# A change to a kernel

A Trainium2 kernel in Tile for eight cores. Each change is traced through the code before it is run; then its result is given, and at the end why.

## The inputs

From the reference program:

~~~python
kernel_name = 'mk_seq_postln_d1_jaxref_r8_4a5c0c'
_drawn_inputs = setup_float32
def setup_float32(seed: int=0):
    np.random.seed(seed)
    _w = jnp.asarray
    def _L0_attn_setup():
        import jax, jax.numpy as jnp
        import numpy as np
        B, T, C, NF = (8, 256, 128, 64)
        EPS = 1e-06
        def mmnorm(x):
            return x / (jnp.max(jnp.abs(x), axis=-1, keepdims=True) + EPS)
        def _scanner(y, x, freq_W, freq_b, out_W, out_b):
            z = jnp.concatenate([y, x], axis=-1)
            f = z @ freq_W + freq_b
            z = jnp.concatenate([jnp.sin(f), jnp.cos(f)], -1) @ out_W + out_b
            return mmnorm(z)
        key = jax.random.key(0)
        ks = jax.random.split(key, 8)
        def w(k, shape, fan_in):
            return jax.random.normal(k, shape, jnp.float32) * (1.0 / np.sqrt(fan_in))
        return {'x': jax.random.normal(ks[0], (B, T, C), jnp.float32), 'attn_W': w(ks[1], (C, 2 * C), C), 'attn_b': jnp.zeros((2 * C,), jnp.float32), 'freq_W': w(ks[2], (2 * C, NF), 2 * C), 'freq_b': jnp.zeros((NF,), jnp.float32), 'out_W': w(ks[3], (2 * NF, C), 2 * NF), 'out_b': jnp.zeros((C,), jnp.float32), 'proj_W': w(ks[4], (C, C), C), 'proj_b': jnp.zeros((C,), jnp.float32), 'identity': jax.random.uniform(ks[5], (C,), jnp.float32)}
    _L0_attn_in = _L0_attn_setup()
    def _L0_ffn_setup():
        import jax, jax.numpy as jnp
        import numpy as np
        TOP_K = 2
        key = jax.random.key(0)
        k1, k2, k3, k4 = jax.random.split(key, 4)
        B, S, H, I, E = (2, 256, 128, 512, 8)
        return {'hidden_states': jax.random.normal(k1, (B, S, H), jnp.float32), 'gate_w': jax.random.normal(k2, (E, H), jnp.float32) * 0.02, 'gate_up_proj': jax.random.normal(k3, (E, 2 * I, H), jnp.float32) * 0.02, 'down_proj': jax.random.normal(k4, (E, H, I), jnp.float32) * 0.02}
    _L0_ffn_in = _L0_ffn_setup()
    _d = {'L0_attn_x': _L0_attn_in['x'], 'L0_attn_attn_W': _L0_attn_in['attn_W'], 'L0_attn_attn_b': _L0_attn_in['attn_b'], 'L0_attn_freq_W': _L0_attn_in['freq_W'], 'L0_attn_freq_b': _L0_attn_in['freq_b'], 'L0_attn_out_W': _L0_attn_in['out_W'], 'L0_attn_out_b': _L0_attn_in['out_b'], 'L0_attn_proj_W': _L0_attn_in['proj_W'], 'L0_attn_proj_b': _L0_attn_in['proj_b'], 'L0_attn_identity': _L0_attn_in['identity'], 'L0_ffn_gate_w': _L0_ffn_in['gate_w'], 'L0_ffn_gate_up_proj': _L0_ffn_in['gate_up_proj'], 'L0_ffn_down_proj': _L0_ffn_in['down_proj']}
    _x0 = _d['L0_attn_x']
    _d['L0_attn_x'] = jax.random.normal(jax.random.fold_in(jax.random.key(0), 1), (8, 512, 128), dtype=_x0.dtype)
    del _x0
    return _d
def setup_float32(seed=0):
    import zlib
    import numpy as np
    out = dict(_drawn_inputs(seed))
    spreads = {'L0_attn_attn_b': (0.0, 0.1),
     'L0_attn_freq_b': (0.0, 0.1),
     'L0_attn_out_b': (0.0, 0.1),
     'L0_attn_proj_b': (0.0, 0.1)}
    factors = {'L0_ffn_gate_w': 7.786, 'L0_ffn_gate_up_proj': 6.804, 'L0_ffn_down_proj': 6.815}
    for name, (base, spread) in spreads.items():
        noise = np.random.default_rng([zlib.crc32(name.encode()), seed]).standard_normal(out[name].shape)
        drawn = base * np.exp(spread * noise) if base else spread * noise
        out[name] = jnp.asarray(drawn.astype(out[name].dtype))
    for name, factor in factors.items():
        out[name] = (out[name] * factor).astype(out[name].dtype)
    return out
def setup_inputs():
    return {k: jnp.asarray(v).astype(jnp.bfloat16) for k, v in setup_float32(0).items()}
~~~

## The kernel

This version passes the check below. Lines that stand in the diff are not repeated here, as marked.

~~~python
import math
from contextlib import ExitStack
import concourse.bass as bass
import concourse.tile as tile
from concourse import masks, mybir
from concourse.libnrt import (
    PhysicalAddress,
    get_dma_mask_from_physical,
    logical_to_physical_core_id,
)
A = mybir.AluOpType
F = mybir.ActivationFunctionType
DT = mybir.dt
X = mybir.AxisListType.X
INV2PI = 1.0 / (2.0 * math.pi)
TWO_PI = 6.2831845
MAGIC = 12582912.0
EPS_MM = 1e-6
EPS_LN = 1e-5
C = 128
T = 512
# ... lines 22 to 27 stand in the diff
        "L0_attn_x": (ax, None, None),
        "L0_ffn_gate_up_proj": (ax, None, None),
        "L0_ffn_down_proj": (ax, None, None),
    }
def kernel(tc, ins, outs):
    nc = tc.nc
    f32, f16, bf16 = DT.float32, DT.float16, DT.bfloat16
    out = outs[0]
    x_d = ins["L0_attn_x"]
    PE = nc.tensor
    with (
        ExitStack() as stack,
        tc.sbuf_pool(name="cst", bufs=1) as cst,
        tc.sbuf_pool(name="stp", bufs=2) as stp,
        tc.sbuf_pool(name="ffn", bufs=3) as fp,
        tc.psum_pool(name="pA", bufs=3) as pA,
        tc.psum_pool(name="pB", bufs=3) as pB,
        tc.psum_pool(name="pC", bufs=2) as pC,
    ):
        ACT, SP = mybir.EngineType.Activation, mybir.EngineType.SP
        x_tok = cst.tile([P, NCH, C], bf16, name="x_tok")
        xv = x_d[0].rearrange("(c p) d -> p c d", p=P)
        nc.sync.dma_start(out=x_tok[:, 0:2], in_=xv[:, 0:2])
        aW = cst.tile([P, 2 * C], bf16, name="aW")
        nc.scalar.dma_start(out=aW[:], in_=ins["L0_attn_attn_W"][:, :])
        nc.sync.dma_start(out=x_tok[:, 2:4], in_=xv[:, 2:4])
        oW = cst.tile([P, C], bf16, name="oW")
        nc.scalar.dma_start(out=oW[:], in_=ins["L0_attn_out_W"][:, :])
        fW = cst.tile([P, 2, 64], bf16, name="fW")
        nc.sync.dma_start(
            out=fW[:], in_=ins["L0_attn_freq_W"][:, :].rearrange("(a p) f -> p a f", p=P)
        )
        ab = cst.tile([P, 2], bf16, name="ab")
        nc.gpsimd.dma_start(
            out=ab[:], in_=ins["L0_attn_attn_b"][:].rearrange("(a p) -> p a", p=P)
        )
        zcol = cst.tile([P, 2], bf16, name="zcol")
        nc.gpsimd.dma_start(out=zcol[:, 0:1], in_=ins["L0_attn_out_b"][:].unsqueeze(1))
        nc.gpsimd.dma_start(out=zcol[:, 1:2], in_=ins["L0_attn_identity"][:].unsqueeze(1))
        fbrow = cst.tile([P, 64], bf16, name="fbrow")
        nc.vector.memset(fbrow[:], 0.0)
        nc.sync.dma_start(out=fbrow[0:1, :], in_=ins["L0_attn_freq_b"][:].unsqueeze(0))
        nc.scalar.dma_start(out=fbrow[32:33, :], in_=ins["L0_attn_freq_b"][:].unsqueeze(0))
        browb = cst.tile([1, C], bf16, name="browb")
        nc.sync.dma_start(out=browb[:], in_=ins["L0_attn_out_b"][:].unsqueeze(0))
        gup_n = cst.tile([P, 2, 4 * C], bf16, name="gup_n")
        nc.sync.dma_start(
            out=gup_n[:],
            in_=ins["L0_ffn_gate_up_proj"][0].rearrange("(s p j) h -> p s (j h)", s=2, p=P),
        )
        dn_n = cst.tile([P, 4 * P], bf16, name="dn_n")
# ... lines 79 to 87 stand in the diff
        masks.make_identity(nc, id16[:])
        idb = cst.tile([P, P], bf16, name="idb")
        nc.vector.tensor_copy(out=idb[:], in_=id16[:])
# ... lines 91 to 96 stand in the diff
        warm = cst.tile([P, 1], f32, name="warm")
        nc.scalar.activation(warm[:], nhalf[:], F.Silu)
        one0 = cst.tile([P, P], f16, name="one0")
        nc.vector.memset(one0[:], 0.0)
        nc.vector.memset(one0[0:1, :], 1.0)
        fones = cst.tile([P, 2 * P], f16, name="fones")
        nc.vector.memset(fones[:], 0.0)
        nc.vector.memset(fones[0:1, :], 1.0)
        nc.vector.memset(fones[32:33, :], 1.0)
        nc.vector.memset(fones[64:65, 0:P], 1.0)
        zl = cst.tile([P, P], f16, name="zl")
        nc.vector.memset(zl[:], 0.0)
        brow = cst.tile([P, 256], f16, name="brow")
        nc.vector.memset(brow[:], 0.0)
        fbl = cst.tile([P, 2, 64], f16, name="fbl")
        nc.vector.memset(fbl[:], 0.0)
        recv = [cst.tile([P, E - 1, 2, C], bf16, name=f"recv{h}") for h in range(2)]
        for h in range(2):
            nc.gpsimd.memset(recv[h][:], 0.0)
        wT = cst.tile([P, E, 12, P], bf16, name="wT")
        wd = cst.tile([P, 2, 2, 64], f16, name="wd")
        for h in range(2):
            nc.vector.tensor_scalar(
                out=wd[:, :, h, :], in0=fW[:], scalar1=INV2PI, scalar2=None, op0=A.mult
            )
        wab = cst.tile([P, 2, 64], f16, name="wab")
        nc.vector.tensor_copy(out=wab[:], in_=wd[:, :, 0, :])
        wabf = wab[:].rearrange("p a f -> p (a f)")
        abf = cst.tile([P, 2], f32, name="abf")
        nc.vector.tensor_copy(out=abf[:], in_=ab[:])
        nc.vector.tensor_copy(out=zl[:, 0:1], in_=zcol[:, 0:1])
        nc.vector.tensor_copy(out=zl[:, 64:65], in_=zcol[:, 1:2])
        xT = cst.tile([P, T], bf16, name="xT")
        qT = cst.tile([P, T], f16, name="qT")
        for h in range(2):
            hs = slice(h * 256, h * 256 + 256)
            xT_ps = pC.tile([P, 256], bf16, name=f"xT_ps{h}", tag="c")
            for c in range(2):
                PE.transpose(xT_ps[:, c * P : (c + 1) * P], x_tok[:, h * 2 + c, :], idb[:])
            nc.vector.tensor_copy(out=xT[:, hs], in_=xT_ps[:])
            q_ps = pB.tile([P, 256], f32, name=f"q_ps{h}", tag="f")
            PE.matmul(q_ps[:], aW[:, 0:C], xT[:, hs], start=True, stop=True)
            nc.scalar.activation(qT[:, hs], q_ps[:], F.Identity, bias=abf[:, 0:1])
        b_ps = pA.tile([P, P], f32, name="b_ps", tag="zu")
        PE.matmul(b_ps[:], zl[:], wabf, start=True, stop=True)
        fbf = cst.tile([P, 2, 64], f32, name="fbf")
        for h in range(2):
            nc.vector.tensor_scalar(
                out=fbf[:, h, :], in0=fbrow[:], scalar1=INV2PI, scalar2=0.25 * h,
                op0=A.mult, op1=A.add,
            )
        fbh = cst.tile([P, 2, 64], f16, name="fbh")
        nc.vector.tensor_copy(out=fbh[:], in_=fbf[:])
        nc.vector.tensor_copy(out=fbl[0:1], in_=fbh[0:1])
        nc.vector.tensor_sub(out=fbl[32:33], in0=fbf[32:33], in1=fbh[32:33])
        nc.vector.tensor_copy(
            out=fbl[64:65], in_=b_ps[64:65, 0:64].unsqueeze(1).broadcast_to([1, 2, 64])
        )
        fblf = fbl[:].rearrange("p a f -> p (a f)")
        nc.vector.tensor_copy(out=brow[0:1, 0:C], in_=browb[:])
        nc.vector.tensor_copy(out=brow[0:1, C:256], in_=b_ps[0:1, :])
        oWT_ps = pC.tile([P, P], bf16, name="oWT_ps", tag="c")
        PE.transpose(oWT_ps[:], oW[:], idb[:])
        oWT = cst.tile([P, P], f16, name="oWT")
        nc.vector.tensor_copy(out=oWT[:], in_=oWT_ps[:])
        rzu = cst.tile([P, 256], f16, name="rzu")
        nc.vector.tensor_copy(out=rzu[:, 0:C], in_=oW[:])
        m_ps = pC.tile([P, P], f32, name="m_ps", tag="c")
        PE.matmul(m_ps[:], oWT[:], wabf, start=True, stop=True)
        nc.vector.tensor_copy(out=rzu[:, C:256], in_=m_ps[:])
        vT = cst.tile([P, T], f32, name="vT")
# ... lines 168 to 200 stand in the diff
                shared_outs=[wT[:], recv[0][:], recv[1][:]], sems=3,
# ... lines 202 to 209 stand in the diff
                me = int(arm) % 128
                near, far, fmask = [], [], 0
                for r in range(8):
                    ph = phys(arm, r)
                    pa = PhysicalAddress.from_phys(ph, node_id=arm.node_id_4)
                    d = bass.Dst(wT[:, rank], rid=pa.rid, pnc=pa.pnc, write_sem=wsem.sem)
                    mk = get_dma_mask_from_physical(me, ph) if r != rank else 0xFFFF
                    if mk == 0xFFFF:
                        near.append(d)
                    else:
                        far.append(d)
                        fmask |= mk
                cc.remote_dma_fused(
                    [
                        bass.RemoteDMATransfer(dma_engine_mask=fmask, src=bass.Src(wmine[:]), dsts=far),
                        bass.RemoteDMATransfer(dma_engine_mask=0xFFFF & ~fmask, src=bass.Src(wmine[:]), dsts=near),
# ... lines 226 to 383 stand in the diff
                        y[:, b], hh[:, j2].rearrange("k (p b) -> k b p", b=2)[:, b, :],
# ... lines 385 to 405 stand in the diff
                pa = PhysicalAddress.from_phys(root, node_id=arm.node_id_4)
                if rank == 0:
                    total = sum(
                        bin(get_dma_mask_from_physical(phys(arm, r), root)).count("1") for r in range(1, 8)
                    )
                    cc.wait_inc(hsem[h], total, acquire=[recv[h][:]])
                else:
                    cc.remote_dma(
                        recv[h][:, rank - 1], o_sb[h][:], remote_sem=hsem[h], pid=pa.pnc, routing_id=pa.rid,
# ... lines 415 to 433 stand in the diff
~~~

## The check

Each version is built for the chip and then run in the instruction-level simulator with its race detector on. The run must end, and the outputs must be finite and agree with the reference within bounds. A version can fail by a data race, a semaphore race, a deadlock, NaN or inf, wrong values, a read of memory that it has not written, or a refusal by the build. The simulator fills memory that was never written with NaN and refuses most reads of bytes that still belong to an earlier tile. Tile gives a tile its slot at its first write; tiles of one tag take their slots in the order in which the code first writes them, while other ready work may be reordered; a deadlock over slots is found when the kernel is built.

## Change 1, to the kernel above

~~~diff
--- before.py
+++ after.py
@@ -22,6 +22,72 @@
 NCH = 4
 E = 8
 P = 128
+class Order:
+    POST = {"pe": 196, "dve": 150, "act": 190, "pool": 75}
+    SELF = {"pe": 0, "dve": 125, "act": 150, "pool": 75}
+    def __init__(self, bufs):
+        self.ops, self.bufs = [], bufs
+        self.writer, self.readers = {}, {}
+    def add(self, eng, occ, prio, fn, r=(), w=(), alloc=None, lag=0, post=0):
+        o = dict(eng=eng, occ=occ, prio=prio, fn=fn, deps=set(), alloc=alloc, i=len(self.ops),
+                 toks=set(r) | set(w), lag=lag, post=post, start=None)
+        for t in r:
+            if t in self.writer:
+                o["deps"].add(self.writer[t])
+        for t in w:
+            if t in self.writer:
+                o["deps"].add(self.writer[t])
+            o["deps"].update(self.readers.get(t, ()))
+        for t in r:
+            self.readers.setdefault(t, []).append(o["i"])
+        for t in w:
+            self.writer[t] = o["i"]
+            self.readers[t] = []
+        o["deps"].discard(o["i"])
+        self.ops.append(o)
+    def end(self, d, eng):
+        d = self.ops[d]
+        return d["start"] + d["occ"] + (self.SELF if d["eng"] == eng else self.POST)[d["eng"]] + d["post"]
+    def run(self):
+        users = {}
+        for o in self.ops:
+            for t in o["toks"]:
+                users.setdefault(t, []).append(o["i"])
+        held = {p: [] for p in self.bufs}
+        free = {}
+        todo = list(self.ops)
+        order = []
+        while todo:
+            best = None
+            for o in todo:
+                if any(self.ops[d]["start"] is None for d in o["deps"]):
+                    continue
+                t = max([self.end(d, o["eng"]) for d in o["deps"]], default=0)
+                if o["alloc"]:
+                    pool, tok = o["alloc"]
+                    h = held[pool]
+                    if len(h) >= self.bufs[pool]:
+                        us = users[h[-self.bufs[pool]]]
+                        if any(self.ops[u]["start"] is None for u in us):
+                            continue
+                        t = max([t] + [self.end(u, o["eng"]) for u in us])
+                t = max(t, free.get(o["eng"], 0))
+                key = (t + o["lag"], o["prio"], o["i"])
+                if best is None or key < best[0]:
+                    best = (key, t, o)
+            assert best is not None
+            _, t, o = best
+            o["start"] = t
+            free[o["eng"]] = t + o["occ"]
+            if o["alloc"]:
+                held[o["alloc"][0]].append(o["alloc"][1])
+            todo.remove(o)
+            order.append(o)
+        order.sort(key=lambda o: (o["start"], o["i"]))
+        self.order = order
+    def issue(self):
+        for o in self.order:
+            o["fn"]()
 def input_shard_spec():
     ax = ("core_a", "core_b", "hbm")
     return {
@@ -79,9 +145,8 @@
         nc.sync.dma_start(out=dn_n[:], in_=ins["L0_ffn_down_proj"][0])
         pW = cst.tile([P, C], bf16, name="pW")
         nc.sync.dma_start(out=pW[:], in_=ins["L0_attn_proj_W"][:, :])
-        pbrow = cst.tile([P, C], bf16, name="pbrow")
-        nc.vector.memset(pbrow[:], 0.0)
-        nc.sync.dma_start(out=pbrow[0:1, :], in_=ins["L0_attn_proj_b"][:].unsqueeze(0))
+        pbc = cst.tile([P, 1], bf16, name="pbc")
+        nc.sync.dma_start(out=pbc[:], in_=ins["L0_attn_proj_b"][:].unsqueeze(1))
         gw = cst.tile([E, C], bf16, name="gw")
         nc.sync.dma_start(out=gw[:], in_=ins["L0_ffn_gate_w"][:, :])
         id16 = cst.tile([P, P], f16, name="id16")
@@ -91,6 +156,10 @@
         nid16 = cst.tile([P, P], f16, name="nid16")
         nc.vector.tensor_scalar(
             out=nid16[:], in0=id16[:], scalar1=-1.0, scalar2=None, op0=A.mult
+        )
+        jc = cst.tile([P, P], f16, name="jc")
+        nc.vector.tensor_scalar(
+            out=jc[:], in0=id16[:], scalar1=-1.0 / C, scalar2=None, op0=A.add
         )
         nhalf = cst.tile([P, 1], f32, name="nhalf")
         nc.vector.memset(nhalf[:], -0.5)
@@ -168,33 +237,8 @@
         xpb = cst.tile([P, NCH, C], f32, name="xpb")
         gwT = cst.tile([P, E], bf16, name="gwT")
         wmine = cst.tile([P, 12, P], bf16, name="wmine")
-        def prep_w(g):
-            ps = pC.tile([P, 4, P], bf16, name=f"tw{g}", tag="c")
-            for j in range(4):
-                if g < 2:
-                    src = gup_n[:, g, j * C : (j + 1) * C]
-                else:
-                    src = dn_n[:].rearrange("p (i j) -> p j i", j=4)[:, j, :]
-                PE.transpose(ps[:, j, :], src, idb[:])
-            nc.scalar.copy(
-                out=wmine[:, g * 4 : g * 4 + 4].rearrange("p j i -> p (j i)"),
-                in_=ps[:].rearrange("p j i -> p (j i)"),
-            )
-        def prep_v(h):
-            hs = slice(h * 256, h * 256 + 256)
-            v_ps = pC.tile([P, 256], f32, name=f"v_ps{h}", tag="c")
-            PE.matmul(v_ps[:], aW[:, C : 2 * C], xT[:, hs], start=True, stop=True)
-            nc.scalar.activation(vT[:, hs], v_ps[:], F.Identity, bias=abf[:, 1:2])
-        def prep_x(h):
-            xp = pC.tile([P, 2, C], f32, name=f"xp{h}", tag="c")
-            for c in range(2):
-                PE.matmul(xp[:, c], idb[:], x_tok[:, h * 2 + c, :], start=(c == 0), stop=False, skip_group_check=True)
-                PE.matmul(xp[:, c], one0[:], pbrow[:], start=False, stop=True, skip_group_check=True)
-            nc.scalar.copy(out=xpb[:, h * 2 : h * 2 + 2], in_=xp[:])
-        def prep_g():
-            gwT_ps = pC.tile([P, E], bf16, name="gwT_ps", tag="c")
-            PE.transpose(gwT_ps[:], gw[:], idb[0:E, 0:E])
-            nc.scalar.copy(out=gwT[:], in_=gwT_ps[:])
+        def phys(arm, r):
+            return logical_to_physical_core_id(arm.logical - arm.logical % 8 + r, arm.node_id_4, trn_type="TRN2")
         cc = stack.enter_context(
             tc.collective(
                 replica_groups=[list(range(8))],
@@ -202,8 +246,31 @@
             )
         )
         wsem, *hsem = cc.sems
-        def phys(arm, r):
-            return logical_to_physical_core_id(arm.logical - arm.logical % 8 + r, arm.node_id_4, trn_type="TRN2")
+        S = Order({"A": 3, "B": 3, "C": 2})
+        t = {}
+        def psum(key, pool, shape, dtype=f32):
+            p, tag = {"A": (pA, "zu"), "B": (pB, "f"), "C": (pC, "c")}[pool]
+            t[key] = p.tile(shape, dtype, name="_".join(map(str, key)), tag=tag)
+            return t[key]
+        def sb(key, shape, dtype=f32, tag=None, pool=None):
+            t[key] = (pool or fp).tile(shape, dtype, name="_".join(map(str, key)), tag=tag or str(key[0]))
+            return t[key]
+        MM = lambda n: n * 0.515
+        def w_pe(g):
+            ps = psum(("tw", g), "C", [P, 4, P], bf16 if g < 2 else f32)
+            for j in range(4):
+                if g < 2:
+                    PE.transpose(ps[:, j, :], gup_n[:, g, j * C : (j + 1) * C], idb[:])
+                else:
+                    PE.matmul(
+                        ps[:, j, :], dn_n[:].rearrange("p (i j) -> p j i", j=4)[:, j, :], jc[:],
+                        start=(j == 0), stop=True, skip_group_check=True,
+                    )
+        def w_act(g, h):
+            nc.scalar.copy(
+                out=wmine[:, g * 4 + 2 * h : g * 4 + 2 * h + 2].rearrange("p j i -> p (j i)"),
+                in_=t["tw", g][:, 2 * h : 2 * h + 2].rearrange("p j i -> p (j i)"),
+            )
         def share_w():
             for arm in tc.SwitchCoreId([mybir.EngineType.Pool], n=256):
                 rank = arm.logical % 8
@@ -226,158 +293,232 @@
                     ]
                 )
             cc.wait_inc(wsem, 64, acquire=[wT[:]])
-        prep = [
-            None, lambda: prep_w(0), lambda: prep_w(1), lambda: prep_w(2), share_w,
-            lambda: prep_v(0), lambda: prep_v(1), prep_g, lambda: prep_x(0), lambda: prep_x(1),
-        ]
+        for g in range(3):
+            S.add("pe", 264, 12, lambda g=g: w_pe(g), w=[("tw", g)], alloc=("C", ("tw", g)), lag=200)
+            for h in range(2):
+                S.add("act", 264, 12, lambda g=g, h=h: w_act(g, h), r=[("tw", g)], w=[("wm", g, h)], lag=100)
+        S.add("pool", 400, 12, share_w, r=[("wm", g, h) for g in range(3) for h in range(2)], w=[("wT",)], post=6000)
+        def v_pe(h):
+            v_ps = psum(("v_ps", h), "C", [P, 256])
+            PE.matmul(v_ps[:], aW[:, C : 2 * C], xT[:, h * 256 : h * 256 + 256], start=True, stop=True)
+        def x_pe(h):
+            xp = psum(("xp", h), "C", [P, 2, C])
+            for c in range(2):
+                PE.matmul(xp[:, c], xT[:, (2 * h + c) * P : (2 * h + c + 1) * P], jc[:], start=(c == 0), stop=False, skip_group_check=True)
+                PE.matmul(xp[:, c], pbm[:], jc[:], start=False, stop=True, skip_group_check=True)
+        pbm = cst.tile([P, P], f16, name="pbm")
+        pbf = cst.tile([P, 1], f32, name="pbf")
+        pWT = cst.tile([P, C], f16, name="pWT")
+        pWc = cst.tile([P, C], f16, name="pWc")
+        def pbm_dve():
+            nc.vector.tensor_copy(out=pbf[:], in_=pbc[:])
+            nc.vector.tensor_scalar(out=pbm[:], in0=id16[:], scalar1=0.0, scalar2=pbf[:], op0=A.mult, op1=A.add)
+        def p1_pe():
+            PE.transpose(psum(("p1",), "C", [P, C], bf16)[:], pW[:], idb[:])
+        def p2_pe():
+            PE.matmul(psum(("p2",), "C", [P, C])[:], pWT[:], jc[:], start=True, stop=True)
+        def g_pe():
+            PE.transpose(psum(("gwp",), "C", [P, E], bf16)[:], gw[:], idb[0:E, 0:E])
+        for h in range(2):
+            S.add("pe", 132, 30, lambda h=h: v_pe(h), w=[("v_ps", h)], alloc=("C", ("v_ps", h)), lag=200)
+            S.add("act", 358, 30, lambda h=h: nc.scalar.activation(
+                vT[:, h * 256 : h * 256 + 256], t["v_ps", h][:], F.Identity, bias=abf[:, 1:2]),
+                r=[("v_ps", h)], w=[("vT", h)], lag=100)
+        S.add("dve", 260, 31, pbm_dve, w=[("pbm",)], lag=100)
+        for h in range(2):
+            S.add("pe", 264, 40, lambda h=h: x_pe(h), r=[("pbm",)], w=[("xp", h)], alloc=("C", ("xp", h)), lag=200)
+            S.add("act", 264, 40, lambda h=h: nc.scalar.copy(out=xpb[:, h * 2 : h * 2 + 2], in_=t["xp", h][:]),
+                r=[("xp", h)], w=[("xpb", h)], lag=100)
+        S.add("pe", 66, 50, p1_pe, w=[("p1",)], alloc=("C", ("p1",)), lag=200)
+        S.add("act", 158, 50, lambda: nc.scalar.copy(out=pWT[:], in_=t["p1",][:]), r=[("p1",)], w=[("pWT",)], lag=100)
+        S.add("pe", 66, 50, p2_pe, r=[("pWT",)], w=[("p2",)], alloc=("C", ("p2",)), lag=200)
+        S.add("act", 158, 50, lambda: nc.scalar.copy(out=pWc[:], in_=t["p2",][:]), r=[("p2",)], w=[("pWc",)], lag=100)
+        S.add("pe", 66, 55, g_pe, w=[("gwp",)], alloc=("C", ("gwp",)), lag=200)
+        S.add("act", 90, 55, lambda: nc.scalar.copy(out=gwT[:], in_=t["gwp",][:]), r=[("gwp",)], w=[("gwT",)], lag=100)
         wa2 = wd[:, 0].rearrange("p h f -> p (h f)")
         wb2 = wd[:, 1].rearrange("p h f -> p (h f)")
-        us = [None] * NCH
-        dgs = [None] * NCH
         steps = [1, 2, 4, 8, 16, 32, 64, 128, 256]
-        rl = [None] * NCH
-        scl = [None] * NCH
+        SCALED = (1, 3)
+        ua = lambda k, i: t["u", k, i][:, 0].rearrange("p h f -> p (h f)")
+        ub = lambda k, i: t["u", k, i][:, 1].rearrange("p h f -> p (h f)")
+        rot = lambda k, i: id16 if i in SCALED else t["dg", k, i]
+        def f_bias(k, c, n):
+            f = psum(("f", k, c), "B", [P, P])
+            w = min(n, P)
+            rhs = fones[:, P - w : 2 * P - w] if c * P < n else fones[:, P : 2 * P]
+            PE.matmul(f[:], fblf, rhs, start=True, stop=False, skip_group_check=True)
+        def f_mm(k, c, lo, hi, lhsT, rhs):
+            PE.matmul(t["f", k, c][:, lo:hi], lhsT(), rhs(), start=False, stop=False, skip_group_check=True)
+        def f_sub(k, c):
+            PE.matmul(t["f", k, c][:], nid16[:], t["kk", k, c][:], start=False, stop=True, skip_group_check=True)
+        def d_kk(k, c):
+            kk = sb(("kk", k, c), [P, P], f16, f"kk{c}", stp)
+            nc.vector.tensor_scalar(
+                out=kk[:], in0=t["f", k, c][:], scalar1=MAGIC, scalar2=MAGIC, op0=A.add, op1=A.subtract
+            )
+        def a_sin(k, c):
+            sc = sb(("sc", k, c), [P, P], f16, f"sc{c}", stp)
+            nc.scalar.activation(sc[:], t["f", k, c][:], F.Sin, scale=TWO_PI)
+        def z_bias(k, c, w):
+            zu = psum(("zu", k, c), "A", [P, 256])
+            PE.matmul(zu[:, 0:w], one0[:], brow[:, 0:w], start=True, stop=False, skip_group_check=True)
+        def z_mm(k, c, w):
+            PE.matmul(t["zu", k, c][:, 0:w], t["sc", k, c][:], rzu[:, 0:w], start=False, stop=True, skip_group_check=True)
+        def d_max(k, c):
+            m = sb(("m", k, c), [P, 1], f32, f"m{c}", stp)
+            nc.vector.tensor_reduce(
+                out=m[:], in_=t["zu", k, c][:, 0:C], axis=X, op=A.max, apply_absolute_value=True
+            )
+        def d_me(k, c):
+            me = sb(("me", k, c), [P, 1], f32, f"me{c}", stp)
+            nc.vector.tensor_scalar(out=me[:], in0=t["m", k, c][:], scalar1=EPS_MM, scalar2=None, op0=A.add)
+        def d_r(k, c):
+            nc.vector.reciprocal(sb(("r", k, c), [P, 1], f32, f"r{c}", stp)[:], t["me", k, c][:])
+        def a_u(k, c):
+            u = sb(("u", k, c), [P, 2, 2, 64], f16, f"u{c}", stp)
+            uin = t["zu", k, c][:, C:256].rearrange("p (a f) -> p a f", a=2).unsqueeze(2).broadcast_to([P, 2, 2, 64])
+            if c in SCALED:
+                nc.scalar.activation(u[:], uin, F.Copy, scale=t["r", k, c][:])
+            else:
+                nc.scalar.copy(out=u[:], in_=uin)
+        def d_dg(k, c):
+            dg = sb(("dg", k, c), [P, P], f16, f"dg{c}", stp)
+            nc.vector.tensor_scalar(out=dg[:], in0=id16[:], scalar1=t["r", k, c][:], scalar2=None, op0=A.mult)
         for k, n in enumerate(steps):
             last = k == len(steps) - 1
-            ous, odgs = list(us), list(dgs)
             for c in range(NCH):
-                f = pB.tile([P, P], f32, name=f"f{k}_{c}", tag="f")
-                if c * P < n:
-                    w = min(n, P)
-                    rhs = fones[:, P - w : 2 * P - w]
+                pr = 10 * k + c
+                f = ("f", k, c)
+                S.add("pe", 66, pr + 9, lambda k=k, c=c, n=n: f_bias(k, c, n), w=[f], alloc=("B", f), lag=60)
+                mms = []
+                cs = lambda i: slice(i * P, (i + 1) * P)
+                if k == 0:
+                    lo = 1 if c == 0 else 0
+                    mms.append((0, P, lambda: wb2, lambda c=c: qT[:, cs(c)], []))
+                    mms.append((lo, P, lambda: wa2, lambda c=c, lo=lo: qT[:, c * P + lo - 1 : c * P + P - 1], []))
                 else:
-                    rhs = fones[:, P : 2 * P]
-                PE.matmul(f[:], fblf, rhs, start=True, stop=False, skip_group_check=True)
-                if k == 0:
-                    PE.matmul(f[:], wb2, qT[:, c * P : (c + 1) * P], start=False, stop=False, skip_group_check=True)
-                    lo = 1 if c == 0 else 0
-                    PE.matmul(
-                        f[:, lo:P], wa2, qT[:, c * P + lo - 1 : c * P + P - 1],
-                        start=False, stop=True, skip_group_check=True,
-                    )
-                else:
-                    ub = lambda i: ous[i][:, 1].rearrange("p h f -> p (h f)")
-                    ua = lambda i: ous[i][:, 0].rearrange("p h f -> p (h f)")
+                    j = k - 1
+                    src = lambda i: [("u", j, i)] + ([] if i in SCALED else [("dg", j, i)])
                     if n < P:
                         if c > 0:
-                            PE.matmul(f[:, 0:n], ua(c - 1), odgs[c - 1][:, P - n : P], start=False, stop=False, skip_group_check=True)
-                        PE.matmul(f[:, n:P], ua(c), odgs[c][:, 0 : P - n], start=False, stop=False, skip_group_check=True)
+                            mms.append((0, n, lambda j=j, c=c: ua(j, c - 1), lambda j=j, c=c, n=n: rot(j, c - 1)[:, P - n : P], src(c - 1)))
+                        mms.append((n, P, lambda j=j, c=c: ua(j, c), lambda j=j, c=c, n=n: rot(j, c)[:, 0 : P - n], src(c)))
                     elif c >= n // P:
-                        PE.matmul(f[:], ua(c - n // P), odgs[c - n // P][:], start=False, stop=False, skip_group_check=True)
-                    PE.matmul(f[:], ub(c), odgs[c][:], start=False, stop=True, skip_group_check=True)
-                kk = stp.tile([P, P], f16, name=f"kk{k}_{c}", tag=f"kk{c}")
-                nc.vector.tensor_scalar(
-                    out=kk[:], in0=f[:], scalar1=MAGIC, scalar2=MAGIC, op0=A.add, op1=A.subtract
-                )
-                PE.matmul(f[:], nid16[:], kk[:], start=False, stop=True, skip_group_check=True)
-                sc = stp.tile([P, P], f16, name=f"sc{k}_{c}", tag=f"sc{c}")
-                nc.scalar.activation(sc[:], f[:], F.Sin, scale=TWO_PI)
+                        i = c - n // P
+                        mms.append((0, P, lambda j=j, i=i: ua(j, i), lambda j=j, i=i: rot(j, i)[:], src(i)))
+                    mms.append((0, P, lambda j=j, c=c: ub(j, c), lambda j=j, c=c: rot(j, c)[:], src(c)))
+                for lo, hi, l, r_, rd in mms:
+                    S.add("pe", MM(hi - lo), pr, lambda k=k, c=c, a=(lo, hi, l, r_): f_mm(k, c, *a), r=rd, w=[f])
+                S.add("dve", 198, pr, lambda k=k, c=c: d_kk(k, c), r=[f], w=[("kk", k, c)], post=50)
+                S.add("pe", 66, pr, lambda k=k, c=c: f_sub(k, c), r=[("kk", k, c)], w=[f])
+                S.add("act", 158, pr, lambda k=k, c=c: a_sin(k, c), r=[f], w=[("sc", k, c)])
                 w = C if last else 256
-                zu = pA.tile([P, 256], f32, name=f"zu{k}_{c}", tag="zu")
-                PE.matmul(zu[:, 0:w], one0[:], brow[:, 0:w], start=True, stop=False, skip_group_check=True)
-                PE.matmul(zu[:, 0:w], sc[:], rzu[:, 0:w], start=False, stop=True, skip_group_check=True)
-                m = stp.tile([P, 1], f32, name=f"m{k}_{c}", tag=f"m{c}")
-                nc.vector.tensor_reduce(
-                    out=m[:], in_=zu[:, 0:C], axis=X, op=A.max, apply_absolute_value=True
-                )
-                me = stp.tile([P, 1], f32, name=f"me{k}_{c}", tag=f"me{c}")
-                nc.vector.tensor_scalar(out=me[:], in0=m[:], scalar1=EPS_MM, scalar2=None, op0=A.add)
-                r = stp.tile([P, 1], f32, name=f"r{k}_{c}", tag=f"r{c}")
-                nc.vector.reciprocal(r[:], me[:])
-                if last:
-                    rl[c], scl[c] = r, sc
-                    continue
-                u = stp.tile([P, 2, 2, 64], f16, name=f"u{k}_{c}", tag=f"u{c}")
-                uin = zu[:, C:256].rearrange("p (a f) -> p a f", a=2).unsqueeze(2).broadcast_to([P, 2, 2, 64])
-                if c % 2 == 0:
-                    nc.scalar.copy(out=u[:], in_=uin)
-                    dg = stp.tile([P, P], f16, name=f"dg{k}_{c}", tag=f"dg{c}")
-                    nc.vector.tensor_scalar(out=dg[:], in0=id16[:], scalar1=r[:], scalar2=None, op0=A.mult)
-                else:
-                    nc.scalar.activation(u[:], uin, F.Copy, scale=r[:])
-                    dg = id16
-                us[c], dgs[c] = u, dg
-            for _ in range(2 if k > 0 else 1):
-                if prep:
-                    fn = prep.pop(0)
-                    if fn:
-                        fn()
-        while prep:
-            prep.pop(0)()
-        def layernorm(src, dst, tag):
-            st = fp.tile([P, 6], f32, name=f"st{tag}", tag="st")
-            nc.vector.bn_stats(st[:], src)
-            mv = fp.tile([P, 2], f32, name=f"mv{tag}", tag="mv")
-            nc.vector.bn_aggr(mv[:], st[:])
-            ve = fp.tile([P, 1], f32, name=f"ve{tag}", tag="ve")
-            nc.vector.tensor_scalar(out=ve[:], in0=mv[:, 1:2], scalar1=EPS_LN, scalar2=None, op0=A.add)
-            rs = fp.tile([P, 1], f32, name=f"rs{tag}", tag="rs")
-            nc.gpsimd.tensor_tensor(rs[:], ve[:], nhalf[:], A.pow)
+                zu = ("zu", k, c)
+                S.add("pe", MM(w), pr + 9, lambda k=k, c=c, w=w: z_bias(k, c, w), w=[zu], alloc=("A", zu), lag=60)
+                S.add("pe", MM(w), pr, lambda k=k, c=c, w=w: z_mm(k, c, w), r=[("sc", k, c)], w=[zu])
+                S.add("dve", 198, pr, lambda k=k, c=c: d_max(k, c), r=[zu], w=[("m", k, c)])
+                S.add("dve", 69, pr, lambda k=k, c=c: d_me(k, c), r=[("m", k, c)], w=[("me", k, c)])
+                S.add("dve", 75, pr, lambda k=k, c=c: d_r(k, c), r=[("me", k, c)], w=[("r", k, c)])
+                if not last:
+                    if c in SCALED:
+                        S.add("act", 358, pr, lambda k=k, c=c: a_u(k, c), r=[zu, ("r", k, c)], w=[("u", k, c)])
+                    else:
+                        S.add("act", 264, pr + 5, lambda k=k, c=c: a_u(k, c), r=[zu, ("m", k, c)], w=[("u", k, c)])
+                        S.add("dve", 163, pr, lambda k=k, c=c: d_dg(k, c), r=[("r", k, c)], w=[("dg", k, c)])
+        L = len(steps) - 1
+        x1T = cst.tile([P, T], f16, name="x1T")
+        def d_sq(key, src):
+            v = sb(("ve",) + key, [P, 1], f32, "ve")
+            j = sb(("jk",) + key, [P, C], f32, "jk")
+            nc.vector.tensor_tensor_reduce(
+                out=j[:], in0=src, in1=src, scale=1.0 / C, scalar=EPS_LN, op0=A.mult, op1=A.add, accum_out=v[:]
+            )
+        def g_pow(key):
+            nc.gpsimd.tensor_tensor(sb(("rs",) + key, [P, 1], f32, "rs")[:], t[("ve",) + key][:], nhalf[:], A.pow)
+        def d_scale(key, dst, src):
+            nc.vector.tensor_scalar(out=dst, in0=src, scalar1=t[("rs",) + key][:], scalar2=None, op0=A.mult)
+        def zT_bias(c):
+            PE.matmul(psum(("zT", c), "B", [P, P])[:], brow[:, 0:C], one0[:], start=True, stop=False)
+        def zT_mm(c):
+            PE.matmul(t["zT", c][:], rzu[:, 0:C], t["sc", L, c][:], start=False, stop=True)
+        def d_y(c):
+            nc.vector.tensor_tensor(
+                out=sb(("yT", c), [P, P], f16)[:], in0=t["zT", c][:], in1=vT[:, c * P : (c + 1) * P], op=A.mult
+            )
+        def h_mm(c):
+            PE.matmul(psum(("h", c), "A", [P, C])[:], t["yT", c][:], pWc[:], start=True, stop=True)
+        def d_xr(c):
+            nc.vector.scalar_tensor_tensor(
+                out=sb(("xr", c), [P, C])[:], in0=t["h", c][:], scalar=t["r", L, c][:], in1=xpb[:, c],
+                op0=A.mult, op1=A.add,
+            )
+        def x_T(c):
+            PE.transpose(psum(("xt", c), "C", [P, P], f16)[:], t["x1", c][:], id16[:])
+        for c in range(NCH):
+            pr = 100 + c
+            S.add("pe", 66, pr, lambda c=c: zT_bias(c), w=[("zT", c)], alloc=("B", ("zT", c)), lag=60)
+            S.add("pe", 66, pr, lambda c=c: zT_mm(c), r=[("sc", L, c)], w=[("zT", c)])
+            S.add("dve", 202, pr, lambda c=c: d_y(c), r=[("zT", c), ("vT", c // 2)], w=[("yT", c)], post=50)
+            S.add("pe", 66, pr, lambda c=c: h_mm(c), r=[("yT", c), ("pWc",)], w=[("h", c)], alloc=("A", ("h", c)))
+            S.add("dve", 263, pr, lambda c=c: d_xr(c), r=[("h", c), ("r", L, c), ("xpb", c // 2)], w=[("xr", c)])
+            S.add("dve", 200, pr, lambda c=c: d_sq(("a", c), t["xr", c][:]), r=[("xr", c)], w=[("ve", c)])
+            S.add("pool", 505, pr, lambda c=c: g_pow(("a", c)), r=[("ve", c)], w=[("rs", c)])
+            S.add("dve", 196, pr, lambda c=c: d_scale(("a", c), sb(("x1", c), [P, C], f16)[:], t["xr", c][:]), r=[("rs", c), ("xr", c)], w=[("x1", c)])
+            S.add("pe", 66, pr, lambda c=c: x_T(c), r=[("x1", c)], w=[("xt", c)], alloc=("C", ("xt", c)))
+            S.add("act", 158, pr, lambda c=c: nc.scalar.copy(out=x1T[:, c * P : (c + 1) * P], in_=t["xt", c][:]), r=[("xt", c)], w=[("x1T", c)])
+        ces, accs = {}, {}
+        def l_mm(h, b):
+            tv = x1T[:, h * 256 : h * 256 + 256].rearrange("k (p b) -> k b p", b=2)[:, b, :]
+            lx = psum(("lx", h, b), "C", [P, E + C])
+            PE.matmul(lx[:, 0:E], tv, gwT[:], start=True, stop=True, skip_group_check=True)
+            PE.matmul(lx[:, E : E + C], tv, jc[:], start=False, stop=True, skip_group_check=True)
+        def d_m8(h, b):
+            m8 = sb(("m8", h, b), [P, 8])
+            nc.vector.max(out=m8[:], in_=t["lx", h, b][:, 0:E])
+        def d_ns(h, b):
+            m8 = t["m8", h, b]
             nc.vector.tensor_scalar(
-                out=dst, in0=src, scalar1=mv[:, 0:1], scalar2=rs[:], op0=A.subtract, op1=A.mult
-            )
-        x1T = cst.tile([P, T], f16, name="x1T")
-        def mid(c):
-            cs = slice(c * P, (c + 1) * P)
-            zT = pC.tile([P, P], f32, name=f"zT{c}", tag="c")
-            PE.matmul(zT[:], brow[:, 0:C], one0[:], start=True, stop=False)
-            PE.matmul(zT[:], rzu[:, 0:C], scl[c][:], start=False, stop=True)
-            yT = fp.tile([P, P], f16, name=f"yT{c}", tag="yT")
-            nc.vector.tensor_tensor(out=yT[:], in0=zT[:], in1=vT[:, cs], op=A.mult)
-            h_ps = pC.tile([P, C], f32, name=f"h{c}", tag="c")
-            PE.matmul(h_ps[:], yT[:], pW[:], start=True, stop=True)
-            xr = fp.tile([P, C], f32, name=f"xr{c}", tag="xr")
+                out=sb(("ns", h, b), [P, 1])[:], in0=m8[:, 0:1], scalar1=m8[:, 1:2], scalar2=-0.5, op0=A.add, op1=A.mult
+            )
+        def a_th(h, b):
+            nc.scalar.activation(sb(("th", h, b), [P, E])[:], t["lx", h, b][:, 0:E], F.Tanh, bias=t["ns", h, b][:])
+        def a_acc(h, b):
+            accs[h, b] = cst.tile([P, C], f32, name=f"acc{h}{b}")
+            nc.scalar.copy(out=accs[h, b][:], in_=t["lx", h, b][:, E : E + C])
+        def d_sg(h, b):
+            nc.vector.tensor_scalar(out=sb(("sg", h, b), [P, E])[:], in0=t["th", h, b][:], scalar1=0.5, scalar2=0.5, op0=A.mult, op1=A.add)
+        def d_ce(h, b):
+            ces[h, b] = cst.tile([P, E], f32, name=f"ce{h}{b}")
             nc.vector.scalar_tensor_tensor(
-                out=xr[:], in0=h_ps[:], scalar=rl[c][:], in1=xpb[:, c], op0=A.mult, op1=A.add
-            )
-            x1 = fp.tile([P, C], f16, name=f"x1{c}", tag="x1")
-            layernorm(xr[:], x1[:], f"a{c}")
-            xt_ps = pC.tile([P, P], f16, name=f"xt{c}", tag="c")
-            PE.transpose(xt_ps[:], x1[:], id16[:])
-            nc.scalar.copy(out=x1T[:, cs], in_=xt_ps[:])
-        ces, accs = {}, {}
-        def route(h, b):
-            tv = x1T[:, h * 256 : h * 256 + 256].rearrange("k (p b) -> k b p", b=2)[:, b, :]
-            lx = pC.tile([P, E + C], f32, name=f"lx{h}{b}", tag="c")
-            PE.matmul(lx[:, 0:E], tv, gwT[:], start=True, stop=True, skip_group_check=True)
-            PE.matmul(lx[:, E : E + C], tv, id16[:], start=False, stop=True, skip_group_check=True)
-            lg = lx[:, 0:E]
-            m8 = fp.tile([P, 8], f32, name=f"m8{h}{b}", tag="m8")
-            nc.vector.max(out=m8[:], in_=lg)
-            ns = fp.tile([P, 1], f32, name=f"ns{h}{b}", tag="ns")
-            nc.vector.tensor_scalar(
-                out=ns[:], in0=m8[:, 0:1], scalar1=m8[:, 1:2], scalar2=-0.5, op0=A.add, op1=A.mult
-            )
-            th = fp.tile([P, E], f32, name=f"th{h}{b}", tag="th")
-            nc.scalar.activation(th[:], lg, F.Tanh, bias=ns[:])
-            acc = cst.tile([P, C], f32, name=f"acc{h}{b}")
-            nc.scalar.copy(out=acc[:], in_=lx[:, E : E + C])
-            sg = fp.tile([P, E], f32, name=f"sg{h}{b}", tag="sg")
-            nc.vector.tensor_scalar(out=sg[:], in0=th[:], scalar1=0.5, scalar2=0.5, op0=A.mult, op1=A.add)
-            ce = cst.tile([P, E], f32, name=f"ce{h}{b}")
-            nc.vector.scalar_tensor_tensor(
-                out=ce[:], in0=lg, scalar=m8[:, 1:2], in1=sg[:], op0=A.is_ge, op1=A.mult
-            )
-            ces[h, b], accs[h, b] = ce, acc
+                out=ces[h, b][:], in0=t["lx", h, b][:, 0:E], scalar=t["m8", h, b][:, 1:2], in1=t["sg", h, b][:], op0=A.is_ge, op1=A.mult
+            )
+        for h in range(2):
+            for b in range(2):
+                pr = 110 + 2 * h + b
+                lx = ("lx", h, b)
+                S.add("pe", 80, pr, lambda h=h, b=b: l_mm(h, b), r=[("x1T", 2 * h), ("x1T", 2 * h + 1), ("gwT",)], w=[lx], alloc=("C", lx))
+                S.add("dve", 80, pr, lambda h=h, b=b: d_m8(h, b), r=[lx], w=[("m8", h, b)])
+                S.add("dve", 130, pr, lambda h=h, b=b: d_ns(h, b), r=[("m8", h, b)], w=[("ns", h, b)])
+                S.add("act", 170, pr, lambda h=h, b=b: a_th(h, b), r=[lx, ("ns", h, b)], w=[("th", h, b)])
+                S.add("act", 158, pr, lambda h=h, b=b: a_acc(h, b), r=[lx, ("th", h, b)], w=[("acc", h, b)])
+                S.add("dve", 70, pr, lambda h=h, b=b: d_sg(h, b), r=[("th", h, b)], w=[("sg", h, b)])
+                S.add("dve", 138, pr, lambda h=h, b=b: d_ce(h, b), r=[lx, ("sg", h, b), ("m8", h, b), ("acc", h, b)], w=[("ce", h, b)])
         HT = T // 2
-        hhs = {}
-        ys = {}
-        def up(h, e, jj):
+        def up_mm(h, e, jj, s):
             tk = slice(h * HT, (h + 1) * HT)
-            g_ps = pA.tile([P, 2, HT], f32, name=f"g{h}{e}{jj}", tag="zu")
-            u_ps = pB.tile([P, 2, HT], f32, name=f"u{h}{e}{jj}", tag="f")
-            for s, ps in ((0, g_ps), (1, u_ps)):
-                for j2 in range(2):
-                    PE.matmul(ps[:, j2, :], wT[:, e, s * 4 + jj * 2 + j2, :], x1T[:, tk], start=(j2 == 0), stop=True, skip_group_check=True)
-            sg = fp.tile([P, 2, HT], bf16, name=f"s{h}{e}{jj}", tag="sgl")
-            nc.scalar.activation(sg[:], g_ps[:], F.Silu)
-            hh = fp.tile([P, 2, HT], bf16, name=f"hh{h}{e}{jj}", tag="hh")
-            nc.vector.tensor_tensor(out=hh[:], in0=u_ps[:], in1=sg[:], op=A.mult)
-            hhs[h, e, jj] = hh
+            ps = psum(("gu"[s], h, e, jj), "AB"[s], [P, 2, HT])
+            for j2 in range(2):
+                PE.matmul(ps[:, j2, :], wT[:, e, s * 4 + jj * 2 + j2, :], x1T[:, tk], start=(j2 == 0), stop=True, skip_group_check=True)
+        def a_silu(h, e, jj):
+            nc.scalar.activation(sb(("s", h, e, jj), [P, 2, HT], bf16)[:], t["g", h, e, jj][:], F.Silu)
+        def d_hh(h, e, jj):
+            nc.vector.tensor_tensor(
+                out=sb(("hh", h, e, jj), [P, 2, HT], bf16)[:], in0=t["u", h, e, jj][:], in1=t["s", h, e, jj][:], op=A.mult
+            )
         def down(h, e, jj):
             if jj == 0:
-                ys[h, e] = pC.tile([P, 2, C], f32, name=f"y{h}{e}", tag="c")
-            y, hh = ys[h, e], hhs.pop((h, e, jj))
+                psum(("y", h, e), "C", [P, 2, C])
+            y, hh = t["y", h, e], t["hh", h, e, jj]
             for j2 in range(2):
                 for b in range(2):
                     PE.matmul(
@@ -385,21 +526,17 @@
                         wT[:, e, 8 + jj * 2 + j2, :],
                         start=(jj == 0 and j2 == 0 and b == 0), stop=(jj == 1 and j2 == 1), skip_group_check=True,
                     )
-            if jj == 1:
-                for b in range(2):
-                    acc, ce = accs[h, b], ces[h, b]
-                    if b == 0 or e == E - 1:
-                        nc.vector.scalar_tensor_tensor(
-                            out=acc[:], in0=y[:, b], scalar=ce[:, e : e + 1], in1=acc[:], op0=A.mult, op1=A.add
-                        )
-                    else:
-                        t = fp.tile([P, C], f32, name=f"t{h}{e}", tag="t")
-                        nc.scalar.activation(t[:], y[:, b], F.Copy, scale=ce[:, e : e + 1])
-                        nc.gpsimd.tensor_tensor(acc[:], acc[:], t[:], A.add)
+        def d_acc(h, e, b):
+            acc, ce = accs[h, b], ces[h, b]
+            nc.vector.scalar_tensor_tensor(
+                out=acc[:], in0=t["y", h, e][:, b], scalar=ce[:, e : e + 1], in1=acc[:], op0=A.mult, op1=A.add
+            )
+        def a_t(h, e, b):
+            nc.scalar.activation(sb(("t", h, e), [P, C])[:], t["y", h, e][:, b], F.Copy, scale=ces[h, b][:, e : e + 1])
+        def g_acc(h, e, b):
+            nc.gpsimd.tensor_tensor(accs[h, b][:], accs[h, b][:], t["t", h, e][:], A.add)
         o_sb = [cst.tile([P, 2, C], bf16, name=f"o_sb{h}") for h in range(2)]
-        def finish(h):
-            for b in range(2):
-                layernorm(accs[h, b][:], o_sb[h][:, b], f"b{h}{b}")
+        def send(h):
             for arm in tc.SwitchCoreId([mybir.EngineType.Pool], n=256):
                 rank = arm.logical % 8
                 root = phys(arm, 0)
@@ -415,19 +552,32 @@
                         dma_engine_mask=get_dma_mask_from_physical(int(arm) % 128, root),
                     )
             ov = out[:, h * HT : (h + 1) * HT, :].rearrange("r (p b) d -> p r b d", b=2)
-            nc.scalar.dma_start(out=ov[:, 0], in_=o_sb[h][:])
+            nc.sync.dma_start(out=ov[:, 0], in_=o_sb[h][:])
             nc.sync.dma_start(out=ov[:, 1:8], in_=recv[h][:])
         for h in range(2):
-            mid(2 * h)
-            mid(2 * h + 1)
+            for e in range(E):
+                for jj in range(2):
+                    pr = 200 + (h * E + e) * 10 + jj * 4
+                    xr_ = [("x1T", 2 * h), ("x1T", 2 * h + 1), ("wT",)]
+                    for s in range(2):
+                        S.add("pe", 264, pr, lambda a=(h, e, jj, s): up_mm(*a), r=xr_, w=[("gu"[s], h, e, jj)], alloc=("AB"[s], ("gu"[s], h, e, jj)))
+                    S.add("act", 478, pr, lambda a=(h, e, jj): a_silu(*a), r=[("g", h, e, jj)], w=[("s", h, e, jj)])
+                    S.add("dve", 602, pr, lambda a=(h, e, jj): d_hh(*a), r=[("u", h, e, jj), ("s", h, e, jj)], w=[("hh", h, e, jj)], post=50)
+                    y = ("y", h, e)
+                    S.add("pe", 264, pr, lambda a=(h, e, jj): down(*a), r=[("hh", h, e, jj)], w=[y], alloc=("C", y) if jj == 0 else None)
+                for b in range(2):
+                    acc, ce = ("acc", h, b), ("ce", h, b)
+                    if b == 0 or e == E - 1:
+                        S.add("dve", 263, pr, lambda a=(h, e, b): d_acc(*a), r=[y, ce], w=[acc])
+                    else:
+                        S.add("act", 251, pr, lambda a=(h, e, b): a_t(*a), r=[y, ce], w=[("t", h, e)])
+                        S.add("pool", 409, pr, lambda a=(h, e, b): g_acc(*a), r=[("t", h, e)], w=[acc])
+            pr = 200 + (h * E + E) * 10
             for b in range(2):
-                route(h, b)
-        its = [(h, e, jj) for h in range(2) for e in range(E) for jj in range(2)]
-        for i, it in enumerate(its):
-            up(*it)
-            if i:
-                down(*its[i - 1])
-            if it == (1, 0, 1):
-                finish(0)
-        down(*its[-1])
-        finish(1)
+                S.add("dve", 200, pr, lambda h=h, b=b: d_sq(("b", h, b), accs[h, b][:]), r=[("acc", h, b)], w=[("ve", h, b)])
+                S.add("pool", 505, pr, lambda h=h, b=b: g_pow(("b", h, b)), r=[("ve", h, b)], w=[("rs", h, b)])
+                S.add("dve", 196, pr, lambda h=h, b=b: d_scale(("b", h, b), o_sb[h][:, b], accs[h, b][:]), r=[("rs", h, b), ("acc", h, b)], w=[("o", h, b)])
+            S.add("pool", 400, pr, lambda h=h: send(h), r=[("o", h, 0), ("o", h, 1)])
+        S.run()
+        with tc.manual_schedule(engines={mybir.EngineType.PE, mybir.EngineType.Activation, mybir.EngineType.DVE, mybir.EngineType.Pool}):
+            S.issue()
~~~

### Trace

1. Hunks in order.
- `Order`: a build-time list scheduler; no chip memory.
- Constants: `pbrow` goes, `pbc` [128,1] comes; `jc` f16 [128,128] added.
- The `prep_*` functions go; `phys` moves above the collective; `S`, `psum`, `sb`, `w_pe`, `w_act` arrive over tags "zu"(3), "f"(3), "c"(2).
- Preparations become `S.add` entries; `pbm`, `pbf`, `pWT`, `pWc` are new.
- The scan becomes entries; even chunks keep `dg`, odd ones keep the scaled `u`.
- `layernorm` becomes `d_sq`, `g_pow`, `d_scale`, without a mean.
- Router, expert and send entries; the `o_sb` DMA moves to `nc.sync`; `S.issue()` runs under `manual_schedule` for four engines.

2. Does the mean vanish legally? `jc` is `id16 + (-1/C)`, so I − 1/128: entries 127/128 and −1/128, both exact in f16. `x_pe` gives `xT.T @ jc`, the token rows minus their means. `pbm[p, tok] = id16*0 + pbf[p]`, so `pbm.T @ jc` is the centred bias on every token. `p1_pe` gives pW transposed, and `pWT.T @ jc` is pW with each row centred, so `h` is centred before the per-token factor `r`. Hence `xr` has zero mean.

3. For the second norm, `w_pe(2)` multiplies `dn_n` [h, i] by `jc`, giving [i, h] centred over h: the transposed layout the old code stored, minus the mean. The residual `lx[:, E:]` uses `jc` too. So `acc` is a sum of centred terms. `d_sq` forms sum(x·x/128) from the initial `EPS_LN`, then power −0.5. The algebra agrees.

4. PSUM flags. `tw` for g=2 is 4·128·4 = 2048 bytes, one bank; j=0 has `start=True`, later j find clear bits and overwrite. `xp`: c=0 starts; c=1 lands on clear columns, then its bias matmul adds. `lx` and `y` keep one start per bank. `f`: `f_bias` starts, and every `f_mm` and `f_sub` adds.

5. `d_kk` now reads `f` while no matmul before it had `stop=True`. Is that read refused? The Trainium skill's PSUM page says `last_mm` behaves as no flag and that a synchronised read in the middle of a group is allowed. The bytes are written, and `skip_group_check=True` stands on each. The chip facts close this; the check's view rests on that flag.

6. Who writes each new name first? `pbc` by DMA, then `pbf` then `pbm` inside `pbm_dve`; `x_pe` lists `("pbm",)`. `pWT` by the copy from `p1`, `pWc` by the copy from `p2`; `h_mm` lists `("pWc",)`. `gwT` and both `x1T` halves are listed by `l_mm`. `accs` and `ces` entries are made in `a_acc` and `d_ce`, and `d_acc` and `a_t` list `ce`; `d_ce` lists `acc`. No dictionary key is read before its function ran.

7. Can the issue order break a dependence? `end` is start plus a positive occupancy, so a dependent starts strictly later, and the sort by start keeps producers first. All PSUM allocations sit on "pe", whose `free` time is monotone, so held order equals issue order. A fourth "f" tile is taken only once every user of the first has a start. Example: f(0,0), f(0,1), f(0,2), then f(0,3) only after `a_sin(0,0)`. `f_bias` has no data dependence, but equal times are settled by `prio`: 12 for (0,3), 19 for (1,0). PSUM slots cannot cycle.

8. SBUF slots are not modelled by `Order`. With `stp` bufs=2, can u(k+2,c) be issued before a reader of u(k,c)? The other-chunk reader is f(k+1,c+1). f(k+2,c) is exactly three "f" tiles later, so its slot needs all users of f(k+1,c+1) issued. For n=256 the reader is f(8,2) of u(7,0), and no u(9,0) exists. `dg` follows the same argument; `kk`, `sc`, `m`, `me`, `r` are consumed within their own chain.

9. `fp` has bufs=3 and four chunks. Could `d_xr(3)` precede `d_scale(0)`, the last reader of xr(0)? From `d_xr(0)` at 0: `d_sq` about 388 to 588, `g_pow` 738 to 1243, `d_scale(0)` ready near 1318. `d_xr(3)` needs h(3), whose "zu" slot waits for `d_xr(0)`: at least 263+150+66+196 = 675. That alone does not close it.

10. The chunks are staggered. "zT" takes the "f" slots after f(8,1), f(8,2), f(8,3), and zT(3) waits for `d_y(0)`. One scan step costs the DVE about 4·540+2·163 ≈ 2490, so chunks sit about 600 apart. Between `d_xr(0)` and `d_xr(3)` the DVE still has chunk 3's max, me and r (342), later `d_y`s (about 400), two `d_xr` (526) and `d_sq`s (400 to 600), some 1700 in all. Once `d_scale(0)` is ready, its priority 100 wins ties. The estimate favours the safe order but is not proof; a wrong order would wait on a later instruction of the same queue.

11. Tag "s": could silu of iteration 3 precede `d_hh(0)`? PE feeds g,u pairs at 528 each, so silu(3) comes near 1584+460 = 2044 after the first `up_mm`, while `d_hh(0)` is ready near 1130. In steady state PE needs 792 per iteration and DVE about 733, so DVE keeps up. "hh": three `d_hh` last 1806, longer than one `down` delay. "t": three experts apart, about 4700, against 409 on Pool. These hold.

12. Bank conflicts: `d_acc(b=0)` on DVE and `a_t(b=1)` on ACT read the same `y` bank with no shared ordering token. Tile serialises same-bank pairs of two engines within a tensor, and issue order makes the edge acyclic. `d_max` against `a_u` carries the `m` or `r` token as well.

13. Semaphores: `share_w` keeps 64 and `acquire=[wT[:]]`; `send` keeps the counts on `hsem`. Pool waits there, yet every peer's send comes from its own Pool without needing rank 0's later work. The `nc.sync` output DMA reads `o_sb` under a Tile dependence.

14. Operands: GpSimd's `tensor_tensor` calls touch only SBUF (`rs`, `ve`, `nhalf`, `acc`, `t`). DVE ops have at most one PSUM tensor: `d_y` has `zT` with `vT`, `d_xr` has `h` with `xpb`, `d_ce` has `lx` with `sg`. `d_sq` reads SBUF twice from the same partitions. Matmul outputs stay within 2 KiB.

15. No certain fault was found. The riskiest new access is the reuse of xr(0)'s slot by `d_xr(3)`, closed only by the timing in step 10 and the lower `prio` of `d_scale(0)`; if it failed it would be a deadlock at build. The forecast is a pass.

Verdict before the run: it passes the check (chance of passing: 70 in 100).

### Result

The version deadlocked.

~~~text
concourse.bass_interp.DeadlockException: Deadlock detected!
Tile hh_0_2_1_1510 (needed by I-1511, InstTensorTensor from kernel.py::515) is waiting for a slot of tag 'hh' of pool 'ffn' (bufs=3); all of that tag's slots are held by hh_0_1_0_1452, hh_0_1_1_1466, hh_0_2_0_1491.
Tile s_0_4_0_1522 (needed by I-1523, InstActivation from kernel.py::513) is waiting for a slot of tag 's' of pool 'ffn' (bufs=3); all of that tag's slots are held by s_0_2_1_1480, s_0_3_0_1493, s_0_3_1_1508.
Tile u_0_4_0_1529 (needed by I-1530, InstMatmult from kernel.py::511) is waiting for a slot of tag 'f' of pool 'pB' (bufs=3); all of that tag's slots are held by u_0_2_1_1476, u_0_3_0_1488, u_0_3_1_1512.
If the tiles on a line above must be live at the same time, raise bufs= for their tag or give some of them another tag.
Core 0, ins I-1521, InstTensorScalarPtr from kernel.py::480 deadlocked waiting for instruction I-1511, InstTensorTensor from kernel.py::515 to start in instruction I-1521
Core 0, ins I-1528, InstTensorTensor from kernel.py::515 deadlocked waiting for instruction I-1521, InstTensorScalarPtr from kernel.py::480 to start in instruction I-1528
Core 0, ins I-1528, InstTensorTensor from kernel.py::515 deadlocked waiting for instruction I-1511, InstTensorTensor from kernel.py::515 to start in instruction I-1528
Core 0, ins I-1531, InstMatmult from kernel.py::511 deadlocked waiting for instruction I-1530, InstMatmult from kernel.py::511 to start in instruction I-1531
Core 0, ins I-1533, InstTensorCopy from kernel.py::487 deadlocked waiting for instruction I-1523, InstActivation from kernel.py::513 to start in instruction I-1533
Core 0, ins I-1535, InstActivation from kernel.py::484 deadlocked waiting for instruction I-1521, InstTensorScalarPtr from kernel.py::480 to complete in instruction I-1535
Core 0, ins I-1535, InstActivation from kernel.py::484 deadlocked waiting for instruction I-1533, InstTensorCopy from kernel.py::487 to start in instruction I-1535
[cut]
~~~

## Trying a fix

I-1511 is `d_hh(0,2,1)`; its "hh" slots are held by (0,1,0), (0,1,1), (0,2,0), so `down(0,1,0)` has not freed one. `down(0,1,0)` needs a "c" slot; the printed tail shows router work pending: I-1521 is `d_ns`, I-1535 `a_th`, I-1533 `a_acc`. Likely (the message is cut) an `lx` of half 1 holds that slot until `d_ce`. But `d_ns` stands behind I-1511 on DVE, closing the cycle. The "s" and "f" lines follow from I-1511. Step 8 noted that `Order` ignores SBUF slots; step 11 trusted durations that left out the "c" wait. `S = Order({"A": 3, "B": 3, "C": 2})` lets `d_hh` run ahead. A repair in `Order`'s slot model must count three-slot `fp` tags; larger `bufs` alone would leave them uncounted. The `stp` rings are covered by data dependences and "f" order.

~~~diff
--- before.py
+++ after.py
@@ -30,5 +30,7 @@
         self.writer, self.readers = {}, {}
     def add(self, eng, occ, prio, fn, r=(), w=(), alloc=None, lag=0, post=0):
-        o = dict(eng=eng, occ=occ, prio=prio, fn=fn, deps=set(), alloc=alloc, i=len(self.ops),
+        allocs = [alloc] if alloc else []
+        allocs += [(x[0], x) for x in w if x[0] in self.bufs and x not in self.writer]
+        o = dict(eng=eng, occ=occ, prio=prio, fn=fn, deps=set(), alloc=allocs, i=len(self.ops),
                  toks=set(r) | set(w), lag=lag, post=post, start=None)
         for t in r:
@@ -64,12 +66,12 @@
                     continue
                 t = max([self.end(d, o["eng"]) for d in o["deps"]], default=0)
-                if o["alloc"]:
-                    pool, tok = o["alloc"]
+                us = []
+                for pool, tok in o["alloc"]:
                     h = held[pool]
                     if len(h) >= self.bufs[pool]:
-                        us = users[h[-self.bufs[pool]]]
-                        if any(self.ops[u]["start"] is None for u in us):
-                            continue
-                        t = max([t] + [self.end(u, o["eng"]) for u in us])
+                        us += users[h[-self.bufs[pool]]]
+                if any(self.ops[u]["start"] is None for u in us):
+                    continue
+                t = max([t] + [self.end(u, o["eng"]) for u in us])
                 t = max(t, free.get(o["eng"], 0))
                 key = (t + o["lag"], o["prio"], o["i"])
@@ -80,6 +82,6 @@
             o["start"] = t
             free[o["eng"]] = t + o["occ"]
-            if o["alloc"]:
-                held[o["alloc"][0]].append(o["alloc"][1])
+            for pool, tok in o["alloc"]:
+                held[pool].append(tok)
             todo.remove(o)
             order.append(o)
@@ -247,5 +249,8 @@
         )
         wsem, *hsem = cc.sems
-        S = Order({"A": 3, "B": 3, "C": 2})
+        S = Order({
+            "A": 3, "B": 3, "C": 2, "yT": 3, "xr": 3, "ve": 3, "rs": 3, "x1": 3, "m8": 3,
+            "ns": 3, "th": 3, "sg": 3, "s": 3, "hh": 3, "t": 3,
+        })
         t = {}
         def psum(key, pool, shape, dtype=f32):
~~~

Each first write of an `fp` tile now waits in `Order.run` until every user of the tile three earlier has a start, so `d_hh(0,2,1)` is issued after `down(0,1,0)`. Each of these tags is written by one engine; `jk` is used only within one instruction. No memory is added. The new risk is that the greedy choice strands itself at `assert best is not None`; the chains traced free their slots in order. A hidden fault in the later sends or values remains possible. Chance of passing: 75 in 100.

The patched version passed the check.

The run confirms that counting the listed `fp` tags in `Order` removes the deadlock; the patched version was not run on a chip. It tests neither the likely "c" link nor any tag alone, so "must count" is proven for no single tag. "Each first write of an `fp` tile" is false: `jk` is not counted. The patch cures the fault. It rules out the issue orders that run ahead of the counted slots; the `stp` rings stay unmodelled.

## Why change 1 failed

Under `manual_schedule` the order from `run()` is the queue order, and it is legal only if it respects the slots of every rotating tag, whether `Order` counts them or the other dependences already force that order. `Order` counted only what came through `alloc=`, and change 1 gave that to PSUM tags alone. Before the change there was no fixed queue order: the loop called `up` and then `down` of the previous iteration, so in code order at most two `hh` tiles awaited their `down`, and Tile could reorder ready work.

On a chip. The build stops while the instructions are being ordered, so no program exists and nothing reaches a chip.

The trace in hindsight. Step 11 went wrong: "three `d_hh` last 1806, longer than one `down` delay". It assumed that `down` runs as soon as `hh` is ready. With `jj == 0` it carries `alloc=("C", y)`, and the two "C" slots are shared with `xt` and `lx` and held by earlier `y` tiles until `d_acc` and `a_t` are placed. Meanwhile PE may go on with `up_mm`, whose "A" and "B" slots `a_silu` and `d_hh` free. Step 11 also took a steady state, whereas the stop falls where router work still mixes with the experts.

Step 8 rightly saw that SBUF slots are unmodelled, but steps 9 and 10 looked only at `xr` and let a rough estimate stand. Step 15 then named `xr` as the riskiest reuse. Step 7's PSUM argument is not contradicted: the patched version leaves the PSUM slot rule as it was and passed.

Step 13 is false where it says "Pool waits there": `cc.wait_inc` as called here executes nothing and holds no engine, and this core's later accesses of the buffers in `acquire=` wait for the count. That had no part in this deadlock.

To carry over. Where a hand-written scheduler fixes queue order, list every rotating tag and check that it is in the scheduler's slot model. For a tag left out, trace its last reader through that reader's own allocations and do not rely on average rates.
